# Earlier transposes on the TensorEngine, and a reordered gain product and remainder step on the VectorEngine, in the grouped conv kernel

A Trainium2 kernel in raw Bass, reviewed for correctness before it was run.

## The reference

~~~python
import numpy as np
import jax
import jax.numpy as jnp
def _softmax(x, axis=-1):
    return jax.nn.softmax(x, axis=axis)
def _gelu(x):
    return jax.nn.gelu(x, approximate=True)
def _silu(x):
    return jax.nn.silu(x)
def _sigmoid(x):
    return jax.nn.sigmoid(x)
def _layernorm(x, axis=-1, eps=1e-5):
    m = jnp.mean(x, axis=axis, keepdims=True)
    v = jnp.var(x, axis=axis, keepdims=True)
    return (x - m) / jnp.sqrt(v + eps)
def _scatter_add(tgt, idx, src, axis=0):
    return tgt.at[idx].add(src)
def _segment_sum(src, seg, n):
    return jax.ops.segment_sum(src, seg, n)
kernel_name = 'mk_conv_preact_d1_conv_nchw512_f99206'
def setup_inputs(seed: int = 0):
    np.random.seed(seed)
    _w = jnp.asarray
    def _rec_inputs():
        import jax
        import jax.numpy as jnp
        _gk = jax.random.key(seed)
        x = -8.268e-05 + 0.9999 * jax.random.normal(jax.random.fold_in(_gk, 1), (32, 512, 56, 56), jnp.float32)
        return x
    x = _rec_inputs()
    def _L0_conv_setup():
        import jax, jax.numpy as jnp
        import numpy as np
        N, C, H, W = (32, 512, 56, 56)
        M = 4
        CM = C // M
        K1 = 5
        K2 = 3
        P2 = 512 // 2
        def _dw_conv(f, kern, dil, pad):
            n, cm, h, w = f.shape
            fr = f.reshape(1, n * cm, h, w)
            kr = kern.reshape(n * cm, 1, kern.shape[-2], kern.shape[-1])
            o = jax.lax.conv_general_dilated(fr, kr, window_strides=(1, 1), padding=[(pad, pad), (pad, pad)], rhs_dilation=(dil, dil), feature_group_count=n * cm, dimension_numbers=('NCHW', 'OIHW', 'NCHW'))
            return o.reshape(n, cm, h, w)
        key = jax.random.key(seed)
        ks = jax.random.split(key, 13)
        s = lambda i, shape: jax.random.normal(ks[i], shape, jnp.float32) * 0.05
        return dict(x=jax.random.normal(ks[0], (N, C, H, W), jnp.float32), W_conv=s(1, (CM, C)), b_conv=s(2, (CM,)), wk=s(3, (K1 * K1,)), bk=s(4, (K1 * K1,)), wck=s(5, ()), bck=s(6, ()), wk2=s(7, (K2 * K2,)), bk2=s(8, (K2 * K2,)), wck2=s(9, ()), bck2=s(10, ()), W_fuse=s(11, (P2, CM)), b_fuse=s(12, (P2,)))
    _L0_conv_all = _L0_conv_setup()
    _L0_conv_in = {k: v for k, v in _L0_conv_all.items() if k in ('W_conv', 'b_conv', 'wk', 'bk', 'wck', 'bck', 'wk2', 'bk2', 'wck2', 'bck2', 'W_fuse', 'b_fuse', )}
    del _L0_conv_all
    return {
        "x": x,
        "L0_conv_W_conv": _L0_conv_in["W_conv"],
        "L0_conv_b_conv": _L0_conv_in["b_conv"],
        "L0_conv_wk": _L0_conv_in["wk"],
        "L0_conv_bk": _L0_conv_in["bk"],
        "L0_conv_wck": _L0_conv_in["wck"],
        "L0_conv_bck": _L0_conv_in["bck"],
        "L0_conv_wk2": _L0_conv_in["wk2"],
        "L0_conv_bk2": _L0_conv_in["bk2"],
        "L0_conv_wck2": _L0_conv_in["wck2"],
        "L0_conv_bck2": _L0_conv_in["bck2"],
        "L0_conv_W_fuse": _L0_conv_in["W_fuse"],
        "L0_conv_b_fuse": _L0_conv_in["b_fuse"],
    }
def reference(x, L0_conv_W_conv, L0_conv_b_conv, L0_conv_wk, L0_conv_bk, L0_conv_wck, L0_conv_bck, L0_conv_wk2, L0_conv_bk2, L0_conv_wck2, L0_conv_bck2, L0_conv_W_fuse, L0_conv_b_fuse):
    import jax
    import jax.numpy as jnp
    def _L0_conv_ref(x, W_conv, b_conv, wk, bk, wck, bck, wk2, bk2, wck2, bck2, W_fuse, b_fuse):
        import jax, jax.numpy as jnp
        import numpy as np
        N, C, H, W = (32, 512, 56, 56)
        M = 4
        CM = C // M
        K1 = 5
        K2 = 3
        P2 = 512 // 2
        def _dw_conv(f, kern, dil, pad):
            n, cm, h, w = f.shape
            fr = f.reshape(1, n * cm, h, w)
            kr = kern.reshape(n * cm, 1, kern.shape[-2], kern.shape[-1])
            o = jax.lax.conv_general_dilated(fr, kr, window_strides=(1, 1), padding=[(pad, pad), (pad, pad)], rhs_dilation=(dil, dil), feature_group_count=n * cm, dimension_numbers=('NCHW', 'OIHW', 'NCHW'))
            return o.reshape(n, cm, h, w)
        f = jax.nn.relu(jnp.einsum('nchw,oc->nohw', x, W_conv) + b_conv[None, :, None, None])
        g = jax.nn.relu(x.mean((2, 3)) @ W_conv.T + b_conv)
        kern1 = ((g[:, :, None] * wk + bk) * wck + bck).reshape(N, CM, K1, K1)
        kern2 = ((g[:, :, None] * wk2 + bk2) * wck2 + bck2).reshape(N, CM, K2, K2)
        o1 = _dw_conv(f, kern1, dil=1, pad=(K1 - 1) // 2)
        o2 = _dw_conv(f, kern2, dil=2, pad=2)
        y1 = jnp.einsum('nchw,oc->nohw', o1, W_fuse) + b_fuse[None, :, None, None]
        y2 = jnp.einsum('nchw,oc->nohw', o2, W_fuse) + b_fuse[None, :, None, None]
        return jnp.concatenate([y1, y2], axis=1)
    def _gn(v, G=32, eps=1e-5):
        B_, C_, H_, W_ = v.shape
        g = v.reshape(B_, G, C_ // G, H_, W_)
        m = jnp.mean(g, axis=(2, 3, 4), keepdims=True)
        s = jnp.var(g, axis=(2, 3, 4), keepdims=True)
        return ((g - m) / jnp.sqrt(s + eps)).reshape(v.shape)
    def _ln_c(v, eps=1e-6):
        m = jnp.mean(v, axis=1, keepdims=True)
        s = jnp.var(v, axis=1, keepdims=True)
        return (v - m) / jnp.sqrt(s + eps)
    def _ln_t(v, eps=1e-5):
        m = jnp.mean(v, axis=-1, keepdims=True)
        s = jnp.var(v, axis=-1, keepdims=True)
        return (v - m) / jnp.sqrt(s + eps)
    def _to_tokens(v):
        B_, C_, H_, W_ = v.shape
        return v.reshape(B_, C_, H_ * W_).transpose(0, 2, 1)
    def _from_tokens(t, like):
        B_, C_, H_, W_ = like.shape
        return t.transpose(0, 2, 1).reshape(B_, C_, H_, W_)
    x = x + _L0_conv_ref(_gn(x), L0_conv_W_conv, L0_conv_b_conv, L0_conv_wk, L0_conv_bk, L0_conv_wck, L0_conv_bck, L0_conv_wk2, L0_conv_bk2, L0_conv_wck2, L0_conv_bck2, L0_conv_W_fuse, L0_conv_b_fuse)
    return x
_drawn_inputs = setup_inputs
def setup_inputs(seed=0):
    import zlib
    import numpy as np
    out = dict(_drawn_inputs(seed))
    spreads = {}
    factors = {'L0_conv_b_conv': 3.98,
     'L0_conv_wk': 64.0,
     'L0_conv_bk': 39.633,
     'L0_conv_wk2': 200.0,
     'L0_conv_bk2': 200.0}
    for name, (base, spread) in spreads.items():
        noise = np.random.default_rng([zlib.crc32(name.encode()), seed]).standard_normal(out[name].shape)
        drawn = base * np.exp(spread * noise) if base else spread * noise
        out[name] = jnp.asarray(drawn.astype(out[name].dtype))
    for name, factor in factors.items():
        out[name] = (out[name] * factor).astype(out[name].dtype)
    return out
~~~

## The kernel before

This version passed the check below.

~~~python
from contextlib import ExitStack
import concourse.bass as bass
from concourse import mybir
ALU = mybir.AluOpType
ACT = mybir.ActivationFunctionType
AX = mybir.AxisListType
F32 = mybir.dt.float32
F32R = mybir.dt.float32r
F16 = mybir.dt.float16
U32 = mybir.dt.uint32
P = 128
N, C, H, W = 32, 512, 56, 56
CM = 128
CT = C // P
CPG = 16
EPS = 1e-5
K1, K2 = 5, 3
HALO = 2
HW = H * W
GROUP_ROWS = 8
GROUPS = H // GROUP_ROWS
CHUNK = GROUP_ROWS * W
BAND_ROWS = GROUP_ROWS // 2
BAND = BAND_ROWS * W
TILE_ROWS, TILE_COLS = 4, 28
TILE = TILE_ROWS * TILE_COLS
ROW_BLOCKS = GROUP_ROWS // TILE_ROWS
COL_BLOCKS = W // TILE_COLS
TILES = ROW_BLOCKS * COL_BLOCKS
WIN_ROWS = TILE_ROWS + 2 * HALO
WIN_COLS = TILE_COLS + 2 * HALO
WIN = WIN_ROWS * WIN_COLS
RING = 2 * GROUPS
AHEAD = RING - 1
CHUNKS = N * GROUPS
Y_BANK = (0, 1, 2, 0)
Y_BANK_BAND = (1, 2)
Y_START = 1
BN = 6
Y_STEP = CT
Y_EDGE = CT // 2
Y_IMAGE = Y_STEP * (GROUPS - 1) + 2 * Y_EDGE
O_IMAGE = 2 * GROUPS
VAR_AT, PAIR_AT, GAIN_AT = 2 * CT, 16, P
NORM_STEPS = 10
ODD, EVEN, TAIL = range(3)
SPLIT = 2.0 ** 11
TOP = 2.0 ** 14
XN_MAX = (CPG * HW) ** 0.5
XN_MEAN_MAX = CPG ** 0.5
TINY = 2.0 ** -60
def window(q):
    left, right = TILE_COLS * q - HALO, TILE_COLS * (q + 1) + HALO
    lo, hi = max(left, 0), min(right, W)
    return lo, hi, lo - left, hi - left
def share(b, band_row):
    top = TILE_ROWS * b - HALO
    lo, hi = max(top, band_row), min(top + WIN_ROWS, band_row + BAND_ROWS)
    return lo - band_row, lo - top, hi - lo
def build(nc, x, w_conv, b_conv, wk, bk, wck, bck, wk2, bk2, wck2, bck2, w_fuse, b_fuse, out):
    x_chunks = x.rearrange("n (t p) h w -> n p t (h w)", p=P)
    out_chunks = out.rearrange("n (t p) h w -> n p t (h w)", p=P)
    with ExitStack() as ctx:
        def sb(name, shape, dt=F32):
            return ctx.enter_context(nc.sbuf_tensor(name, shape, dt))
        def bank(name):
            return ctx.enter_context(nc.psum_tensor(name, [P, 512], F32))
        def sem(name):
            return ctx.enter_context(nc.semaphore(name))
        x_ring = sb("x_ring", [P, CT, RING * CHUNK])
        x_hi = sb("x_hi", [P, CT, CHUNK], F32R)
        x_lo = sb("x_lo", [P, CT, CHUNK], F32R)
        f_row = sb("f_row", [P, COL_BLOCKS, ROW_BLOCKS * TILE])
        gft = sb("gft", [P, TILES * CM])
        gain_rows = sb("gain_rows", [P, CM])
        gain_diag = sb("gain_diag", [P, CM])
        scaled_shift = sb("scaled_shift", [P, WIN])
        ft_hi = sb("ft_hi", [P, 2, 2, TILES * CM], F16)
        ft_lo = sb("ft_lo", [P, 2, 2, TILES * CM], F16)
        o_hi = sb("o_hi", [P, 3, 2, BAND], F32R)
        o_lo = sb("o_lo", [P, 3, 2, BAND], F32R)
        band_hi = sb("band_hi", [P, 2, 2, WIN], F16)
        band_lo = sb("band_lo", [P, 2, 2, WIN], F16)
        band_hi_down = sb("band_hi_down", [P, 2, 2, WIN], F16)
        band_f32 = sb("band_f32", [P, 2, 2, WIN])
        shifts = sb("shifts", [P, WIN_ROWS + 2 * HALO, WIN_COLS + 2 * HALO])
        wconv_raw = sb("wconv_raw", [P, C])
        wfuse_raw = sb("wfuse_raw", [P, 2, CM])
        wconv_t = sb("wconv_t", [P, CT, CM])
        wn = sb("wn", [P, CT, CM])
        wn_hi = sb("wn_hi", [P, CT, CM], F32R)
        wn_lo = sb("wn_lo", [P, CT, CM], F32R)
        wfuse_t = sb("wfuse_t", [P, 2, P])
        wfuse_hi = sb("wfuse_hi", [P, 2, P], F32R)
        wfuse_lo = sb("wfuse_lo", [P, 2, P], F32R)
        ident = sb("ident", [P, P])
        group_avg = sb("group_avg", [P, P])
        ones = sb("ones", [P, P])
        T1, T2 = K1 * K1, K2 * K2
        KC = 2 * T1 + 2 * T2 + 4
        taps_row = sb("taps_row", [1, KC])
        taps = sb("taps", [P, KC])
        tap_coef = sb("tap_coef", [P, 2, T1 + T2])
        bconv = sb("bconv", [P, 1])
        bfuse = sb("bfuse", [P, 2])
        stats = sb("stats", [P, CT, GROUPS * BN])
        chan = sb("chan", [P, CT, 2])
        grp = sb("grp", [P, CT, 2])
        dev = sb("dev", [P, CT])
        dev2 = sb("dev2", [P, CT])
        var = sb("var", [P, CT])
        std = sb("std", [P, CT])
        rstd = sb("rstd", [P, CT])
        newton = sb("newton", [P, CT])
        rvec = sb("rvec", [P, CT])
        shift_pair = sb("shift_pair", [P, CT, 2])
        wsq = sb("wsq", [P, C])
        wnorm2 = sb("wnorm2", [P, C // CPG])
        wnorm = sb("wnorm", [P, C // CPG])
        wreach = sb("wreach", [P, 1])
        babs = sb("babs", [P, 1])
        bound = sb("bound", [P, 4])
        tap_abs = sb("tap_abs", [P, 2, T1 + T2])
        f_scale = sb("f_scale", [P, 1])
        tap_scale = sb("tap_scale", [P, 1])
        o_scale = sb("o_scale", [P, 1])
        bias_f = sb("bias_f", [P, 1])
        gain = sb("gain", [P, 1])
        odd_bank = bank("odd_bank")
        even_bank = bank("even_bank")
        f_bank = bank("f_bank")
        ft_bank = bank("ft_bank")
        y_bank = [bank("y_bank0"), bank("y_bank1"), bank("y_bank2")]
        small_bank = bank("small_bank")
        def band_view(b):
            return b[:, 0:2 * BAND].rearrange("p (k r w) -> p k r w", k=2, w=W)
        odd_v, even_v = band_view(odd_bank), band_view(even_bank)
        def band_columns(b):
            return b[:, 0:2 * BAND].rearrange("p (k n) -> p k n", k=2)
        first_loaded = [sem(f"first_loaded{k}") for k in range(GROUPS)]
        x_loaded = sem("x_loaded")
        y_stored = sem("y_stored")
        params_loaded = sem("params_loaded")
        masks_zeroed = sem("masks_zeroed")
        masks_ready = sem("masks_ready")
        setup_mm = sem("setup_mm")
        wconv_ready = sem("wconv_ready")
        wfuse_ready = sem("wfuse_ready")
        wnorm2_ready = sem("wnorm2_ready")
        wnorm_ready = sem("wnorm_ready")
        bands_ready = sem("bands_ready")
        dve_chain = sem("dve_chain")
        norm_step = sem("norm_step")
        stats_done = sem("stats_done")
        chan_ready = sem("chan_ready")
        grp_done = sem("grp_done")
        dev_ready = sem("dev_ready")
        var_ready = sem("var_ready")
        std_ready = sem("std_ready")
        pair_ready = sem("pair_ready")
        pair_done = sem("pair_done")
        wn_ready = sem("wn_ready")
        bias_ready = sem("bias_ready")
        gain_ready = sem("gain_ready")
        gain_done = sem("gain_done")
        gain_rows_ready = sem("gain_rows_ready")
        coef_ready = sem("coef_ready")
        bands2_step = sem("bands2_step")
        bands2_ready = sem("bands2_ready")
        xh_ready = sem("xh_ready")
        xl_ready = sem("xl_ready")
        f_done = sem("f_done")
        f_ready = sem("f_ready")
        t_done = sem("t_done")
        gft_ready = sem("gft_ready")
        fth_ready = sem("fth_ready")
        ftl_ready = sem("ftl_ready")
        odd_done = sem("odd_done")
        even_done = sem("even_done")
        oh_ready = sem("oh_ready")
        ol_ready = sem("ol_ready")
        y_done = sem("y_done")
        y_added = sem("y_added")
        block = ctx.enter_context(nc.Block())
        def slot(n):
            return (n % 2) * HW
        def group_no(n, j):
            return GROUPS * n + j
        def odd_split(n, j):
            return O_IMAGE * n + 2 * j + 2
        def even_split(n, j):
            return O_IMAGE * n + 2 * j + 1
        def y_no(n, j, t):
            return Y_IMAGE * n + Y_STEP * (j - 1) + Y_EDGE + t + 1
        def y_first(n, t):
            return Y_IMAGE * n + t + 1
        def loaded(n, j):
            return 16 * (group_no(n, j) - GROUPS + 1)
        @block.sync
        def _(sp):
            def load(n, j, signal):
                at = (GROUPS * n + j) * CHUNK
                sp.dma_start(x_ring[:, :, at:at + CHUNK],
                             x_chunks[n, :, :, j * CHUNK:(j + 1) * CHUNK]).then_inc(signal, 16)
            load(0, 0, first_loaded[0])
            sp.dma_start(wconv_raw[:, :], w_conv).then_inc(params_loaded, 16)
            sp.dma_start(wfuse_raw[:, :, :], w_fuse.rearrange("(h p) c -> p h c", p=P)).then_inc(params_loaded, 16)
            sp.dma_start(bconv[:, :], b_conv.rearrange("(p a) -> p a", a=1)).then_inc(params_loaded, 16)
            for h in range(2):
                sp.dma_start(bfuse[:, h:h + 1], b_fuse[h * P:(h + 1) * P].rearrange("(p a) -> p a", a=1))\
                    .then_inc(params_loaded, 16)
            at = 0
            for v, size in ((wk, T1), (bk, T1), (wk2, T2), (bk2, T2), (wck, 1), (bck, 1), (wck2, 1), (bck2, 1)):
                sp.dma_start(taps_row[:, at:at + size], v.rearrange("(a n) -> a n", a=1)).then_inc(params_loaded, 16)
                at += size
            for k in range(1, GROUPS):
                load(0, k, first_loaded[k])
            for k in range(GROUPS, AHEAD):
                load(1, k - GROUPS, x_loaded)
                sp.wait_ge(x_loaded, loaded(1, k - GROUPS))
            START = 16 * (AHEAD - GROUPS)
            sp.sem_inc(y_stored, START)
            def store(k, earlier=True):
                n, j = k // GROUPS, k % GROUPS
                if isinstance(k, int) and k == CHUNKS - 1:
                    sp.wait_ge(y_added, Y_START + Y_IMAGE * N)
                else:
                    sp.wait_ge(y_added, Y_START + y_no(n, j + 1, Y_STEP - 1))
                if earlier:
                    sp.wait_ge(y_stored, 16 * k + START)
                    sp.wait_ge(x_loaded, 16 * k + START if loads else START + 16 * (CHUNKS - AHEAD))
                sp.dma_start(out_chunks[n, :, :, bass.ds(j * CHUNK, CHUNK)],
                             x_ring[:, :, bass.ds((k % RING) * CHUNK, CHUNK)]).then_inc(y_stored, 16)
            def load_ahead(k):
                m = k + AHEAD
                sp.dma_start(x_ring[:, :, bass.ds((m % RING) * CHUNK, CHUNK)],
                             x_chunks[m // GROUPS, :, :, bass.ds(m % GROUPS * CHUNK, CHUNK)]).then_inc(x_loaded, 16)
            loads = True
            store(0, earlier=False)
            load_ahead(0)
            with sp.Fori(1, CHUNKS - AHEAD) as k:
                store(k)
                load_ahead(k)
            loads = False
            with sp.Fori(CHUNKS - AHEAD, CHUNKS - 1) as k:
                store(k)
            store(CHUNKS - 1)
            sp.wait_ge(y_stored, START + 16 * CHUNKS)
        @block.gpsimd
        def _(pool):
            pool.memset(ident[:, :], 0.0).then_inc(masks_zeroed, 1)
            pool.memset(shifts[:, :, :], 0.0).then_inc(masks_zeroed, 1)
            pool.memset(group_avg[:, :], 1.0 / CPG).then_inc(masks_zeroed, 1)
            pool.memset(ones[:, :], 1.0).then_inc(masks_ready, 1)
            pool.wait_ge(masks_zeroed, 3)
            pool.affine_select(out=ident[:, :], in_=ident[:, :], compare_op=ALU.not_equal, fill=1.0,
                               base=0, pattern=[[-1, P]], channel_multiplier=1).then_inc(masks_ready, 1)
            inner = shifts[0:TILE, 2 * HALO:2 * HALO + TILE_ROWS, 2 * HALO:2 * HALO + TILE_COLS]
            pool.affine_select(out=inner, in_=inner, compare_op=ALU.not_equal, fill=1.0, base=0,
                               pattern=[[TILE_COLS, TILE_ROWS], [1, TILE_COLS]],
                               channel_multiplier=-1).then_inc(masks_ready, 1)
            ga = group_avg[:, :].rearrange("p (g e) -> p g e", e=CPG)
            pool.affine_select(out=ga, in_=ga, compare_op=ALU.is_ge, fill=0.0, base=0,
                               pattern=[[-CPG, P // CPG], [0, CPG]], channel_multiplier=1).then_inc(masks_zeroed, 1)
            pool.wait_ge(masks_zeroed, 4)
            pool.affine_select(out=ga, in_=ga, compare_op=ALU.is_ge, fill=0.0, base=CPG - 1,
                               pattern=[[CPG, P // CPG], [0, CPG]], channel_multiplier=-1).then_inc(masks_ready, 1)
            def split_x(n, j, at):
                for t in range(CT):
                    pool.wait_ge(xh_ready, CT * group_no(n, j) + t + 1)
                    pool.tensor_tensor(x_lo[:, t, :], x_ring[:, t, bass.ds(at, CHUNK)],
                                       x_hi[:, t, :].bitcast(F32), ALU.subtract).then_inc(xl_ready, 1)
            def image(n, final):
                here, there = pool.snap(slot(n)), pool.snap(slot(n + 1))
                split_x(n, 2, here + 2 * CHUNK)
                with pool.Fori(0, 4) as jj:
                    split_x(n, jj + 3, here + (jj + 3) * CHUNK)
                if not final:
                    split_x(n + 1, 0, there)
                    split_x(n + 1, 1, there + CHUNK)
            split_x(0, 0, 0)
            pool.wait_ge(coef_ready, 1)
            steps = 0
            scaled = scaled_shift[0:TILE, :].rearrange("p (r c) -> p r c", c=WIN_COLS)
            for tap in range(T2):
                dr, dc = 2 * (tap // K2), 2 * (tap % K2)
                view = shifts[0:TILE, dr:dr + WIN_ROWS, dc:dc + WIN_COLS]
                for ab in range(2):
                    acc = band_f32[0:TILE, ab, 1, :].rearrange("p (r c) -> p r c", c=WIN_COLS)
                    coef = tap_coef[0:TILE, ab, T1 + tap:T1 + tap + 1]
                    pool.tensor_scalar(acc if tap == 0 else scaled, view, coef, None, ALU.mult)\
                        .then_inc(bands2_step, 1)
                    steps += 1
                    pool.wait_ge(bands2_step, steps)
                    if tap > 0:
                        ins = pool.tensor_tensor(acc, acc, scaled, ALU.add)
                        ins.then_inc(bands2_step, 1)
                        steps += 1
                        pool.wait_ge(bands2_step, steps)
            pool.memset(scaled_shift[:, 0:1], 0.0).then_inc(bands2_ready, 1)
            split_x(0, 1, CHUNK)
            with pool.Fori(0, N - 1) as n:
                image(n, False)
            image(N - 1, True)
        @block.scalar
        def _(act):
            def root(n):
                act.wait_ge(var_ready, n + 1)
                nc.scalar.activation(std[:, :], var[:, :], ACT.Sqrt).then_inc(std_ready, 1)
            def round_x(at):
                for t in range(CT):
                    nc.scalar.activation(x_hi[:, t, :], x_ring[:, t, bass.ds(at, CHUNK)],
                                         ACT.Copy).then_inc(xh_ready, 1)
            def make_f(g):
                act.wait_ge(f_done, g + 1)
                by_rows = f_bank[:, 0:CHUNK].rearrange("p (r q c) -> p r q c", q=COL_BLOCKS, c=TILE_COLS)
                by_tiles = f_row[:, :, :].rearrange("p q (r c) -> p r q c", c=TILE_COLS)
                nc.scalar.activation(by_tiles, by_rows, ACT.Relu,
                                     bias=bias_f[:, 0:1], scale=f_scale[:, 0:1]).then_inc(f_ready, 1)
            def round_ft(g, parity):
                act.wait_ge(t_done, g + 1)
                nc.scalar.activation(ft_hi[0:TILE, parity, 0, :], ft_bank[0:TILE, :],
                                     ACT.Copy, scale=1.0 / SPLIT).then_inc(fth_ready, 1)
                act.wait_ge(gft_ready, g + 1)
                nc.scalar.activation(ft_hi[0:TILE, parity, 1, :], gft[0:TILE, :],
                                     ACT.Copy, scale=1.0 / SPLIT).then_inc(fth_ready, 1)
            def round_band(b, to):
                nc.scalar.activation(o_hi[:, to, :, :], band_columns(b), ACT.Copy,
                                     scale=o_scale[:, 0:1]).then_inc(oh_ready, 1)
            def step(n, j, parity, here, there, first=False, last=False, norm=None, more=True):
                g = group_no(n, j)
                if not first:
                    act.wait_ge(odd_done, g)
                    round_band(odd_bank, ODD)
                act.wait_ge(even_done, g + 1)
                round_band(even_bank, EVEN)
                if last:
                    if more:
                        act.wait_ge(bias_ready, n + 2)
                        make_f(g + 1)
                    act.wait_ge(odd_done, g + 1)
                    round_band(odd_bank, TAIL)
                    if more:
                        act.wait_ge(x_loaded, loaded(n + 1, 1))
                        round_x(there + CHUNK)
                elif norm is None:
                    make_f(g + 1)
                    round_x(here + (j + 2) * CHUNK)
                else:
                    make_f(g + 1)
                    if norm:
                        act.wait_ge(x_loaded, loaded(n + 1, 0))
                        round_x(there)
                        root(n + 1)
                if more:
                    round_ft(g + 1, parity)
            def image(n, final):
                here, there = act.snap(slot(n)), act.snap(slot(n + 1))
                step(n, 0, 1, here, there, first=True)
                with act.Fori(0, 2) as jj:
                    step(n, 2 * jj + 1, 0, here, there)
                    step(n, 2 * jj + 2, 1, here, there)
                step(n, 5, 0, here, there, norm=not final)
                step(n, 6, 0, here, there, last=True, more=not final)
            act.wait_ge(wnorm2_ready, 1)
            nc.scalar.activation(wnorm[:, :], wnorm2[:, :], ACT.Sqrt).then_inc(wnorm_ready, 1)
            act.wait_ge(first_loaded[0], 16)
            round_x(0)
            root(0)
            act.wait_ge(bias_ready, 1)
            make_f(0)
            act.wait_ge(first_loaded[1], 16)
            round_x(CHUNK)
            round_ft(0, 0)
            with act.Fori(0, N - 1) as n:
                image(n, False)
            image(N - 1, True)
        @block.vector
        def _(dve):
            links = [0]
            def link(ins):
                links[0] += 1
                ins.then_inc(dve_chain, 1)
                dve.wait_ge(dve_chain, links[0])
            nc.vector.memset(newton[:, :], 0.0).then_inc(y_added, Y_START)
            dve.wait_ge(setup_mm, 1)
            link(nc.vector.tensor_copy(taps[:, :], small_bank[:, 0:KC]))
            s = 2 * T1 + 2 * T2
            for at, a0, b0, T, k in ((0, 0, T1, T1, s), (T1, 2 * T1, 2 * T1 + T2, T2, s + 2)):
                nc.vector.tensor_scalar(tap_coef[:, 1, at:at + T], taps[:, a0:a0 + T], taps[:, k:k + 1],
                                        None, ALU.mult)
                link(nc.vector.tensor_scalar(tap_coef[:, 0, at:at + T], taps[:, b0:b0 + T], taps[:, k:k + 1],
                                             taps[:, k + 1:k + 2], ALU.mult, ALU.add))
            link(nc.vector.tensor_tensor(wsq[:, :], wconv_raw[:, :], wconv_raw[:, :], ALU.mult))
            nc.vector.tensor_reduce(wnorm2[:, :], wsq[:, :].rearrange("p (g e) -> p g e", e=CPG),
                                    AX.X, ALU.add).then_inc(wnorm2_ready, 1)
            link(nc.vector.tensor_scalar(babs[:, :], bconv[:, :], -1.0, None, ALU.mult))
            link(nc.vector.tensor_tensor(babs[:, :], babs[:, :], bconv[:, :], ALU.max))
            dve.wait_ge(wnorm_ready, 1)
            link(nc.vector.tensor_reduce(wreach[:, :], wnorm[:, :], AX.X, ALU.add))
            link(nc.vector.tensor_scalar(bound[:, 0:1], wreach[:, :], XN_MEAN_MAX, babs[:, 0:1], ALU.mult, ALU.add))
            link(nc.vector.tensor_scalar(bound[:, 1:2], wreach[:, :], XN_MAX, babs[:, 0:1], ALU.mult, ALU.add))
            link(nc.vector.tensor_scalar(bound[:, 0:1], bound[:, 0:1], 1.0, None, ALU.max))
            link(nc.vector.tensor_scalar(bound[:, 2:3], bound[:, 1:2], bound[:, 0:1], TINY, ALU.mult, ALU.max))
            link(nc.vector.tensor_scalar(tap_abs[:, :, :], tap_coef[:, :, :], -1.0, None, ALU.mult))
            link(nc.vector.tensor_tensor(tap_abs[:, :, :], tap_abs[:, :, :], tap_coef[:, :, :], ALU.max))
            link(nc.vector.tensor_reduce(bound[:, 3:4], tap_abs[:, :, :].rearrange("p a t -> p (a t)"),
                                         AX.X, ALU.max))
            link(nc.vector.tensor_scalar(bound[:, 3:4], bound[:, 3:4], TINY, None, ALU.max))
            link(nc.vector.tensor_scalar(bound[:, 2:4].bitcast(U32), bound[:, 2:4].bitcast(U32), 0x7F800000,
                                         None, ALU.bitwise_and))
            link(nc.vector.reciprocal(bound[:, 0:2], bound[:, 2:4]))
            nc.vector.tensor_scalar(f_scale[:, :], bound[:, 0:1], TOP * SPLIT, None, ALU.mult)
            nc.vector.tensor_scalar(o_scale[:, :], bound[:, 2:3], 1.0 / TOP, bound[:, 3:4], ALU.mult, ALU.mult)
            link(nc.vector.tensor_scalar(tap_scale[:, :], bound[:, 1:2], TOP, None, ALU.mult))
            link(nc.vector.tensor_scalar(o_scale[:, :], o_scale[:, :], 1.0 / TOP, None, ALU.mult))
            nc.vector.tensor_scalar(tap_coef[:, :, :], tap_coef[:, :, :], tap_scale[:, 0:1], None,
                                    ALU.mult).then_inc(coef_ready, 1)
            dve.wait_ge(coef_ready, 1)
            dve.wait_ge(setup_mm, 2)
            nc.vector.tensor_copy(wconv_t[:, :, :],
                                  y_bank[0][:, :].rearrange("p (t o) -> p t o", t=CT)).then_inc(wconv_ready, 1)
            dve.wait_ge(setup_mm, 3)
            link(nc.vector.tensor_copy(wfuse_t[:, :, :], y_bank[1][:, 0:2 * P].rearrange("p (h o) -> p h o", h=2)))
            link(nc.vector.tensor_copy(wfuse_hi[:, :, :], wfuse_t[:, :, :]))
            nc.vector.tensor_tensor(wfuse_lo[:, :, :], wfuse_t[:, :, :], wfuse_hi[:, :, :].bitcast(F32),
                                    ALU.subtract).then_inc(wfuse_ready, 1)
            def channel_stats(at, k, tiles=range(CT)):
                for t in tiles:
                    ins = nc.vector.bn_stats(stats[:, t, bass.ds(BN * k, BN)], x_ring[:, t, bass.ds(at, CHUNK)])
                return ins
            def small(ins, n, k):
                ins.then_inc(norm_step, 1)
                dve.wait_ge(norm_step, NORM_STEPS * n + k)
            def norm_channels(n):
                dve.wait_ge(stats_done, 2 * n + 2)
                nc.vector.memset(newton[:, :], 0.0)
                for t in range(CT):
                    ins = nc.vector.bn_aggr(chan[:, t, :], stats[:, t, :])
                ins.then_inc(chan_ready, 1)
            def norm_deviations(n):
                dve.wait_ge(grp_done, 2 * n + 1)
                small(nc.vector.tensor_copy(grp[:, :, :], small_bank[:, 0:2 * CT].rearrange("p (t s) -> p t s", s=2)),
                      n, 1)
                small(nc.vector.tensor_tensor(dev[:, :], chan[:, :, 0], grp[:, :, 0], ALU.subtract), n, 2)
                nc.vector.tensor_tensor(dev2[:, :], dev[:, :], dev[:, :], ALU.mult).then_inc(dev_ready, 1)
            def norm_variance(n):
                dve.wait_ge(grp_done, 2 * n + 2)
                nc.vector.scalar_tensor_tensor(var[:, :], small_bank[:, VAR_AT:VAR_AT + CT], EPS, grp[:, :, 1],
                                               ALU.add, ALU.add).then_inc(var_ready, 1)
            def norm_factors(n):
                dve.wait_ge(std_ready, n + 1)
                small(nc.vector.reciprocal(rstd[:, :], std[:, :]), n, 3)
                small(nc.vector.tensor_tensor(newton[:, :], rstd[:, :], rstd[:, :], ALU.mult), n, 4)
                small(nc.vector.tensor_tensor(newton[:, :], newton[:, :], var[:, :], ALU.mult), n, 5)
                small(nc.vector.tensor_scalar(newton[:, :], newton[:, :], -0.5, 1.5, ALU.mult, ALU.add), n, 6)
                small(nc.vector.tensor_tensor(rvec[:, :], newton[:, :], rstd[:, :], ALU.mult), n, 7)
                nc.vector.scalar_tensor_tensor(shift_pair[:, :, 0], grp[:, :, 0], -1.0, rvec[:, :],
                                               ALU.mult, ALU.mult)
                nc.vector.tensor_tensor(shift_pair[:, :, 1], dev[:, :], rvec[:, :], ALU.mult).then_inc(pair_ready, 1)
            def norm_weights(n):
                for t in range(CT):
                    ins = nc.vector.tensor_scalar(wn[:, t, :], wconv_t[:, t, :], rvec[:, t:t + 1], None, ALU.mult)
                small(ins, n, 8)
                small(nc.vector.tensor_copy(wn_hi[:, :, :], wn[:, :, :]), n, 9)
                nc.vector.tensor_tensor(wn_lo[:, :, :], wn[:, :, :], wn_hi[:, :, :].bitcast(F32),
                                        ALU.subtract).then_inc(wn_ready, 1)
            def norm_biases(n):
                dve.wait_ge(pair_done, n + 1)
                nc.vector.tensor_scalar(bias_f[:, :], small_bank[:, PAIR_AT:PAIR_AT + 1], bconv[:, 0:1],
                                        f_scale[:, 0:1], ALU.add, ALU.mult).then_inc(bias_ready, 1)
                small(nc.vector.tensor_scalar(gain[:, :], small_bank[:, PAIR_AT + 1:PAIR_AT + 2], bconv[:, 0:1],
                                              0.0, ALU.add, ALU.max), n, 10)
                nc.vector.tensor_scalar(gain_diag[:, :], ident[:, :], gain[:, 0:1], None,
                                        ALU.mult).then_inc(gain_ready, 1)
            def norm_gain(n):
                dve.wait_ge(gain_done, n + 1)
                nc.vector.tensor_copy(gain_rows[:, :], small_bank[:, GAIN_AT:GAIN_AT + CM]).then_inc(gain_rows_ready, 1)
                dve.wait_ge(gain_rows_ready, n + 1)
            for j in range(GROUPS):
                dve.wait_ge(first_loaded[j], 16)
                ins = channel_stats(j * CHUNK, j)
            ins.then_inc(stats_done, 2)
            norm_channels(0)
            norm_deviations(0)
            norm_variance(0)
            norm_factors(0)
            norm_weights(0)
            norm_biases(0)
            norm_gain(0)
            for tap in range(T1):
                dr, dc = tap // K1, tap % K1
                view = shifts[0:TILE, dr:dr + WIN_ROWS, dc:dc + WIN_COLS]
                for ab in range(2):
                    acc = band_f32[0:TILE, ab, 0, :].rearrange("p (r c) -> p r c", c=WIN_COLS)
                    coef = tap_coef[0:TILE, ab, tap:tap + 1]
                    if tap == 0:
                        ins = nc.vector.tensor_scalar(acc, view, coef, None, ALU.mult)
                    else:
                        ins = nc.vector.scalar_tensor_tensor(acc, view, coef, acc, ALU.mult, ALU.add)
                link(ins)
            dve.wait_ge(bands2_ready, 1)
            link(nc.vector.tensor_copy(band_hi[0:TILE, :, :, :], band_f32[0:TILE, :, :, :]))
            nc.vector.tensor_scalar(band_hi_down[0:TILE, :, :, :], band_hi[0:TILE, :, :, :], 1.0 / SPLIT,
                                    None, ALU.mult)
            nc.vector.tensor_tensor(band_lo[0:TILE, :, :, :], band_f32[0:TILE, :, :, :],
                                    band_hi[0:TILE, :, :, :], ALU.subtract).then_inc(bands_ready, 1)
            def rest_of_band(b, to, value):
                dve.wait_ge(oh_ready, value)
                nc.vector.scalar_tensor_tensor(o_lo[:, to, :, :], band_columns(b), o_scale[:, 0:1],
                                               o_hi[:, to, :, :].bitcast(F32),
                                               ALU.mult, ALU.subtract).then_inc(ol_ready, 1)
            def rest_of_ft(g, parity):
                dve.wait_ge(fth_ready, 2 * g + 1)
                gains = gain_rows[0:TILE, :].rearrange("p (a c) -> p a c", a=1).broadcast_to([TILE, TILES, CM])
                nc.vector.scalar_tensor_tensor(ft_lo[0:TILE, parity, 0, :], ft_hi[0:TILE, parity, 0, :], -SPLIT,
                                               ft_bank[0:TILE, :], ALU.mult, ALU.add).then_inc(ftl_ready, 1)
                nc.vector.tensor_tensor(gft[0:TILE, :].rearrange("p (t c) -> p t c", c=CM),
                                        ft_bank[0:TILE, :].rearrange("p (t c) -> p t c", c=CM), gains,
                                        ALU.mult).then_inc(gft_ready, 1)
            def rest_of_gft(g, parity):
                dve.wait_ge(fth_ready, 2 * g + 2)
                nc.vector.scalar_tensor_tensor(ft_lo[0:TILE, parity, 1, :], ft_hi[0:TILE, parity, 1, :], -SPLIT,
                                               gft[0:TILE, :], ALU.mult, ALU.add).then_inc(ftl_ready, 1)
            def add_y(n, j, tiles, at):
                for t in tiles:
                    dve.wait_ge(y_done, y_no(n, j, t))
                    xs = x_ring[:, t, bass.ds(at, CHUNK)]
                    nc.vector.scalar_tensor_tensor(xs, y_bank[Y_BANK[t]][:, 0:CHUNK], bfuse[:, t % 2:t % 2 + 1],
                                                   xs, ALU.add, ALU.add).then_inc(y_added, 1)
            def add_y_band(done, at):
                for h in range(2):
                    dve.wait_ge(y_done, done[h])
                    xs = x_ring[:, h:h + 3:2, bass.ds(at, BAND)]
                    nc.vector.scalar_tensor_tensor(xs, band_columns(y_bank[Y_BANK_BAND[h]]), bfuse[:, h:h + 1],
                                                   xs, ALU.add, ALU.add).then_inc(y_added, 1)
            def next_stats(n, there, k, tiles=range(CT)):
                dve.wait_ge(x_loaded, loaded(n + 1, k))
                return channel_stats(there + k * CHUNK, k, tiles)
            def image(n, final):
                here, there = dve.snap(slot(n)), dve.snap(slot(n + 1))
                rest_of_band(even_bank, EVEN, even_split(n, 0))
                if not final:
                    next_stats(n, there, 0)
                rest_of_ft(group_no(n, 1), 1)
                rest_of_gft(group_no(n, 1), 1)
                add_y_band((y_first(n, 0), y_first(n, 1)), here)
                with dve.Fori(0, 2) as jj:
                    for odd in (1, 0):
                        j = 2 * jj + (1 if odd else 2)
                        at = here + j * CHUNK - BAND
                        rest_of_band(odd_bank, ODD, odd_split(n, j - 1))
                        rest_of_band(even_bank, EVEN, even_split(n, j))
                        if not final:
                            next_stats(n, there, 3 * jj + (1 if odd else 3))
                        add_y(n, j, (0, 1), at)
                        rest_of_ft(group_no(n, j) + 1, 1 - odd)
                        rest_of_gft(group_no(n, j) + 1, 1 - odd)
                        add_y(n, j, (2, 3), at)
                        if not final:
                            ins = next_stats(n, there, 3 * jj + 2, (0, 1) if odd else (2, 3))
                            if not odd:
                                ins.then_inc(stats_done, 1)
                if not final:
                    norm_channels(n + 1)
                rest_of_band(odd_bank, ODD, odd_split(n, 4))
                rest_of_band(even_bank, EVEN, even_split(n, 5))
                if not final:
                    norm_deviations(n + 1)
                    norm_variance(n + 1)
                add_y(n, 5, (0, 1), here + 5 * CHUNK - BAND)
                if not final:
                    norm_factors(n + 1)
                rest_of_ft(group_no(n, 6), 0)
                rest_of_gft(group_no(n, 6), 0)
                if not final:
                    norm_weights(n + 1)
                add_y(n, 5, (2, 3), here + 5 * CHUNK - BAND)
                rest_of_band(odd_bank, ODD, odd_split(n, 5))
                if not final:
                    norm_biases(n + 1)
                rest_of_band(even_bank, EVEN, even_split(n, 6))
                rest_of_band(odd_bank, TAIL, odd_split(n, 6))
                if not final:
                    norm_gain(n + 1)
                add_y(n, 6, range(CT), here + 6 * CHUNK - BAND)
                if not final:
                    rest_of_ft(group_no(n + 1, 0), 0)
                    rest_of_gft(group_no(n + 1, 0), 0)
                add_y_band((y_no(n, GROUPS, 0), y_no(n, GROUPS, 1)), here + HW - BAND)
            rest_of_ft(0, 0)
            rest_of_gft(0, 0)
            with dve.Fori(0, N - 1) as n:
                image(n, False)
            image(N - 1, True)
        @block.tensor
        def _(pe):
            def three(dst, w, m, start, stop):
                nc.tensor.matmul(dst, w[0], m[0], start=start, stop=False)
                nc.tensor.matmul(dst, w[0], m[1], start=False, stop=False)
                return nc.tensor.matmul(dst, w[1], m[0], start=False, stop=stop)
            pe.wait_ge(params_loaded, 16 * 13)
            pe.wait_ge(masks_ready, 4)
            nc.tensor.matmul(small_bank[:, 0:KC], ones[0:1, :], taps_row[:, :], start=True, stop=True)\
                .then_inc(setup_mm, 1)
            for t in range(CT):
                ins = nc.tensor.transpose(y_bank[0][:, t * CM:(t + 1) * CM], wconv_raw[:, t * P:(t + 1) * P],
                                          ident[:, :])
            ins.then_inc(setup_mm, 1)
            for h in range(2):
                ins = nc.tensor.transpose(y_bank[1][:, h * P:(h + 1) * P], wfuse_raw[:, h, :], ident[:, :])
            ins.then_inc(setup_mm, 1)
            def average_channels(n):
                pe.wait_ge(chan_ready, n + 1)
                nc.tensor.matmul(small_bank[:, 0:2 * CT], group_avg[:, :], chan[:, :, :],
                                 start=True, stop=True).then_inc(grp_done, 1)
            def average_deviations(n):
                pe.wait_ge(dev_ready, n + 1)
                nc.tensor.matmul(small_bank[:, VAR_AT:VAR_AT + CT], group_avg[:, :], dev2[:, :],
                                 start=True, stop=True).then_inc(grp_done, 1)
            def conv_of_pair(n):
                pe.wait_ge(pair_ready, n + 1)
                for t in range(CT):
                    ins = nc.tensor.matmul(small_bank[:, PAIR_AT:PAIR_AT + 2], wconv_t[:, t, :], shift_pair[:, t, :],
                                           start=t == 0, stop=t == CT - 1)
                ins.then_inc(pair_done, 1)
            def spread_gain(n):
                pe.wait_ge(gain_ready, n + 1)
                nc.tensor.matmul(small_bank[:, GAIN_AT:GAIN_AT + CM], ones[:, :], gain_diag[:, :],
                                 start=True, stop=True).then_inc(gain_done, 1)
            def conv_in(g):
                if not isinstance(g, int) or g > 0:
                    pe.wait_ge(f_ready, g)
                for t in range(CT):
                    pe.wait_ge(xl_ready, CT * g + t + 1)
                    ins = three(f_bank[:, 0:CHUNK], (wn_hi[:, t, :], wn_lo[:, t, :]),
                                (x_hi[:, t, :], x_lo[:, t, :]), t == 0, t == CT - 1)
                ins.then_inc(f_done, 1)
            def transposes(g):
                pe.wait_ge(f_ready, g + 1)
                for q in range(COL_BLOCKS):
                    for b in range(ROW_BLOCKS):
                        t = ROW_BLOCKS * q + b
                        ins = nc.tensor.transpose(ft_bank[0:TILE, t * CM:(t + 1) * CM],
                                                  f_row[:, q, b * TILE:(b + 1) * TILE], ident[:, :])
                ins.then_inc(t_done, 1)
            def bands(view, band_row, parity, factors=(0, 1), fresh=False):
                pieces = [(a, q, b) for a in factors for q in range(COL_BLOCKS) for b in range(ROW_BLOCKS)
                          if share(b, band_row)[2] > 0]
                for a, q, b in pieces:
                    to_row, win_row, rows = share(b, band_row)
                    lo, hi, c0, c1 = window(q)
                    t = ROW_BLOCKS * q + b
                    dst = view[:, :, to_row:to_row + rows, lo:hi]
                    fh, fl = [v[0:TILE, parity, a, t * CM:(t + 1) * CM] for v in (ft_hi, ft_lo)]
                    bh, bl, bh_down = [v[0:TILE, a, :, :].rearrange("p k (r c) -> p k r c", c=WIN_COLS)
                                       [:, :, win_row:win_row + rows, c0:c1] for v in (band_hi, band_lo, band_hi_down)]
                    first, last = fresh and (a, q, b) == pieces[0], (a, q, b) == pieces[-1]
                    nc.tensor.matmul(dst, fh, bh, start=first, stop=False, skip_group_check=True)
                    nc.tensor.matmul(dst, fh, bl, start=False, stop=False, skip_group_check=True)
                    ins = nc.tensor.matmul(dst, fl, bh_down, start=False, stop=last, skip_group_check=True)
                return ins
            def fuse(n, j, tiles):
                for t in tiles:
                    if t == 0:
                        pe.wait_ge(y_added, Y_START + y_no(n, j, 0) - 1)
                    elif t == 3:
                        pe.wait_ge(y_added, Y_START + y_no(n, j, 0))
                    h = t % 2
                    m = [o[:, ODD:EVEN + 1, t // 2, :] for o in (o_hi, o_lo)]
                    three(y_bank[Y_BANK[t]][:, 0:CHUNK], (wfuse_hi[:, h, :], wfuse_lo[:, h, :]), m,
                          True, True).then_inc(y_done, 1)
            def fuse_band(free, slot):
                for h in range(2):
                    pe.wait_ge(y_added, free[h])
                    m = [o[:, slot, :, :] for o in (o_hi, o_lo)]
                    three(y_bank[Y_BANK_BAND[h]][:, 0:CHUNK], (wfuse_hi[:, h, :], wfuse_lo[:, h, :]), m,
                          True, True).then_inc(y_done, 1)
            def step(n, j, parity, first=False, last=False, norm=False, more=True):
                g = group_no(n, j)
                pe.wait_ge(ftl_ready, 2 * g + 1)
                if not first:
                    bands(odd_v, -BAND_ROWS, parity, (0,))
                bands(even_v, 0, parity, (0,), fresh=first)
                pe.wait_ge(ftl_ready, 2 * g + 2)
                if not first:
                    bands(odd_v, -BAND_ROWS, parity, (1,)).then_inc(odd_done, 1)
                bands(even_v, 0, parity, (1,)).then_inc(even_done, 1)
                if norm:
                    average_channels(n + 1)
                if more:
                    if last:
                        pe.wait_ge(wn_ready, n + 2)
                    conv_in(g + 1)
                if norm:
                    average_deviations(n + 1)
                if not first:
                    pe.wait_ge(ol_ready, odd_split(n, j - 1))
                ins = bands(odd_v, BAND_ROWS, parity, fresh=True)
                if last:
                    ins.then_inc(odd_done, 1)
                    if more:
                        spread_gain(n + 1)
                pe.wait_ge(ol_ready, even_split(n, j))
                if not first:
                    fuse(n, j, range(CT) if last else (0, 1))
                if more:
                    transposes(g + 1)
                if not last:
                    bands(even_v, 2 * BAND_ROWS, parity, fresh=True)
                if first:
                    fuse_band((Y_START + y_first(n, -1),) * 2, EVEN)
                elif last:
                    pe.wait_ge(ol_ready, odd_split(n, j))
                    fuse_band((Y_START + y_no(n, j, 1), Y_START + y_no(n, j, 2)), TAIL)
                else:
                    fuse(n, j, (2, 3))
                if norm:
                    conv_of_pair(n + 1)
            def image(n, final):
                step(n, 0, 0, first=True)
                with pe.Fori(0, 2) as jj:
                    step(n, 2 * jj + 1, 1)
                    step(n, 2 * jj + 2, 0)
                step(n, 5, 1, norm=not final)
                step(n, 6, 0, last=True, more=not final)
            average_channels(0)
            average_deviations(0)
            conv_of_pair(0)
            spread_gain(0)
            pe.wait_ge(wn_ready, 1)
            conv_in(0)
            transposes(0)
            pe.wait_ge(wfuse_ready, 1)
            pe.wait_ge(bands_ready, 1)
            with pe.Fori(0, N - 1) as n:
                image(n, False)
            image(N - 1, True)
_INS = ["x"] + ["L0_conv_" + k for k in
                ("W_conv", "b_conv", "wk", "bk", "wck", "bck", "wk2", "bk2", "wck2", "bck2", "W_fuse", "b_fuse")]
def kernel(**inputs):
    import numpy as _np
    import concourse.bacc as _bacc
    from concourse import mybir as _mybir
    from concourse.bass_utils import run_bass_kernel_spmd as _run
    nc = _bacc.Bacc("TRN2", target_bir_lowering=False, num_devices=1)
    arrays, args = {}, []
    for name in _INS:
        a = _np.ascontiguousarray(inputs[name])
        a = a.reshape(a.shape or (1,))
        arrays[f"in_{name}_dram"] = a
        args.append(nc.dram_tensor(f"in_{name}_dram", a.shape, _mybir.dt.from_np(a.dtype), kind="ExternalInput").ap())
    shape = tuple(inputs["x"].shape)
    args.append(nc.dram_tensor("out_0_dram", shape, _mybir.dt.float32, kind="ExternalOutput").ap())
    build(nc, *args)
    r = _run(nc, [arrays], core_ids=[0])
    return r.results[0]["out_0_dram"]
~~~

## The change

The change shortens the chain from the transposed features to the two fp16 factors that the band matmuls need. The TensorEngine issues `transposes(g + 1)` before it waits for the band remainder and runs the fuse matmuls. The VectorEngine forms the gain product `gft` as soon as `t_done` arrives, beside the ScalarEngine's rounding of the same features, and computes the remainder `ft_lo` afterwards. `rest_of_ft` also moves ahead of `add_y(n, j, (0, 1), at)`, so that the ScalarEngine gets `gft_ready` sooner.

~~~diff
--- before.py
+++ after.py
@@ -510,15 +510,16 @@
                 nc.vector.scalar_tensor_tensor(o_lo[:, to, :, :], band_columns(b), o_scale[:, 0:1],
                                                o_hi[:, to, :, :].bitcast(F32),
                                                ALU.mult, ALU.subtract).then_inc(ol_ready, 1)
             def rest_of_ft(g, parity):
-                dve.wait_ge(fth_ready, 2 * g + 1)
+                dve.wait_ge(t_done, g + 1)
                 gains = gain_rows[0:TILE, :].rearrange("p (a c) -> p a c", a=1).broadcast_to([TILE, TILES, CM])
-                nc.vector.scalar_tensor_tensor(ft_lo[0:TILE, parity, 0, :], ft_hi[0:TILE, parity, 0, :], -SPLIT,
-                                               ft_bank[0:TILE, :], ALU.mult, ALU.add).then_inc(ftl_ready, 1)
                 nc.vector.tensor_tensor(gft[0:TILE, :].rearrange("p (t c) -> p t c", c=CM),
                                         ft_bank[0:TILE, :].rearrange("p (t c) -> p t c", c=CM), gains,
                                         ALU.mult).then_inc(gft_ready, 1)
+                dve.wait_ge(fth_ready, 2 * g + 1)
+                nc.vector.scalar_tensor_tensor(ft_lo[0:TILE, parity, 0, :], ft_hi[0:TILE, parity, 0, :], -SPLIT,
+                                               ft_bank[0:TILE, :], ALU.mult, ALU.add).then_inc(ftl_ready, 1)
             def rest_of_gft(g, parity):
                 dve.wait_ge(fth_ready, 2 * g + 2)
                 nc.vector.scalar_tensor_tensor(ft_lo[0:TILE, parity, 1, :], ft_hi[0:TILE, parity, 1, :], -SPLIT,
                                                gft[0:TILE, :], ALU.mult, ALU.add).then_inc(ftl_ready, 1)
@@ -552,10 +553,10 @@
                         rest_of_band(odd_bank, ODD, odd_split(n, j - 1))
                         rest_of_band(even_bank, EVEN, even_split(n, j))
                         if not final:
                             next_stats(n, there, 3 * jj + (1 if odd else 3))
+                        rest_of_ft(group_no(n, j) + 1, 1 - odd)
                         add_y(n, j, (0, 1), at)
-                        rest_of_ft(group_no(n, j) + 1, 1 - odd)
                         rest_of_gft(group_no(n, j) + 1, 1 - odd)
                         add_y(n, j, (2, 3), at)
                         if not final:
                             ins = next_stats(n, there, 3 * jj + 2, (0, 1) if odd else (2, 3))
@@ -567,12 +568,12 @@
                 rest_of_band(even_bank, EVEN, even_split(n, 5))
                 if not final:
                     norm_deviations(n + 1)
                     norm_variance(n + 1)
+                rest_of_ft(group_no(n, 6), 0)
                 add_y(n, 5, (0, 1), here + 5 * CHUNK - BAND)
                 if not final:
                     norm_factors(n + 1)
-                rest_of_ft(group_no(n, 6), 0)
                 rest_of_gft(group_no(n, 6), 0)
                 if not final:
                     norm_weights(n + 1)
                 add_y(n, 5, (2, 3), here + 5 * CHUNK - BAND)
@@ -700,13 +701,13 @@
                 if last:
                     ins.then_inc(odd_done, 1)
                     if more:
                         spread_gain(n + 1)
+                if more:
+                    transposes(g + 1)
                 pe.wait_ge(ol_ready, even_split(n, j))
                 if not first:
                     fuse(n, j, range(CT) if last else (0, 1))
-                if more:
-                    transposes(g + 1)
                 if not last:
                     bands(even_v, 2 * BAND_ROWS, parity, fresh=True)
                 if first:
                     fuse_band((Y_START + y_first(n, -1),) * 2, EVEN)
~~~

## The check

The check is the build for the chip, then a run in the instruction-level simulator with its race detector on. The run must end, and the outputs must be finite and agree with the reference within bounds. The ways it can end:

A. it passes
B. a data race: two accesses to the same memory (SBUF, PSUM or DRAM) that nothing orders, a PSUM bank conflict among them
C. a semaphore race: a wait that different increments can meet, or an increment or clear that is not ordered with a wait and can change what the wait sees
D. deadlock or hang: instructions wait on each other for ever, whether the build finds the cycle, the simulator stops, or the run times out
E. NaN or inf turns up in an output or on the way
F. wrong values: finite, but they differ from the reference by more than the check allows
G. a read of memory that was never written or still holds another tile's data, or an access out of bounds
H. the build refuses the kernel: no space, an operand or instruction that the hardware rules do not allow, or a check of the builder such as low-precision accumulation
I. the chip stops the program with an error

## The review, before the run

**`ft_bank` readers (least trusted).** Three instructions read this bank for group g: ScalarE's `ft_hi[..., 0, :]` activation, VectorE's `gft` product and VectorE's `ft_lo`.

Before the change, both VectorE reads stood behind `dve.wait_ge(fth_ready, 2 * g + 1)`, which ScalarE raises when its own read completes. The three reads were therefore strictly ordered.

Now the `gft` product follows only `dve.wait_ge(t_done, g + 1)`. ScalarE's read follows only `act.wait_ge(t_done, g + 1)`. The first later link between the two engines is `fth_ready` or `gft_ready`, and both come after these reads. Nothing orders the pair.

Both take partitions 0:112 and all 512 columns, so they share the bank and all four quadrants. Each streams 512 elements, roughly half a microsecond, and one semaphore can release both.

They are both reads, so no value depends on their order. The Trainium skill's "PSUM — Partial Sum Buffer" page, however, counts ScalarE-read against VectorE-read on one bank and quadrant as a collision. Elsewhere the kernel orders every pair of accesses by different engines to one bank: `oh_ready` for the odd and even banks, `f_ready` for `f_bank`, `y_added` for the y banks, and the norm chain for `small_bank`. The earlier pass therefore does not show that the check tolerates such a pair. The remaining doubt is whether the detector counts read against read.

**`ft_bank` overwrite: safe.** Step g begins with `ftl_ready` at 2g+1 and 2g+2. The first follows `gft` and `ft_lo` on VectorE and, through `fth_ready`, ScalarE's read. `transposes(g + 1)` comes later in that step.

**`ft_hi`/`ft_lo` parity: safe.** Group (n,6) and group (n+1,0) both use parity 0. In the last step the moved `transposes(g + 1)` still follows `bands(odd_v, BAND_ROWS, ...)`, and no bands follow it. In other steps the later even bands read the opposite parity from the one being filled.

**`gft`, single buffer: safe.** `rest_of_gft(g)` waits for `fth_ready >= 2g+2`, so ScalarE has read the old `gft` before VectorE rewrites it. VectorE's own read of the new product is ordered through `gft_ready` and `fth_ready`.

**`gain_rows`: safe.** `rest_of_ft(group_no(n, 6), 0)` still precedes `norm_gain(n + 1)`, and group (n+1,0) still follows it.

**`f_row`: safe.** `transposes(g + 1)` waits for `f_ready >= g+2`. `make_f(g + 2)` needs a `conv_in` that is later in PE order.

**Deadlock, middle steps: none found.** VectorE now waits for `t_done = g+2` before `add_y(0, 1)`. PE issues those transposes before `fuse(0, 1)`, needing only `make_f(g + 1)`. ScalarE reaches it after `even_done` and `f_done`, with no wait on `add_y`. VectorE's later `fth_ready` wait needs only ScalarE's first activation.

**Deadlock, step 5: none found.** `root(n + 1)` needs `var_ready`, and `norm_variance` still precedes `rest_of_ft`. `norm_factors` comes later, but the `pair_ready` it raises is needed only by `conv_of_pair` at the end of the step.

**Deadlock, step 6: none found.** `make_f` needs `bias_ready`. VectorE raises it before the `gain_ready` that PE has already awaited in `spread_gain`.

**y banks and x ring: safe.** Tile 3 still waits for tile 0's add before reusing bank 0. The y instructions keep their order and counts. `ol_ready` still guards the fuse operands and the fresh write of `even_bank`.

**Semaphores: safe.** `t_done` gains a second waiter but keeps one producer and one increment per group. `fth_ready` and `ftl_ready` keep two per group, and `gft_ready` one.

**Shapes and numerics: safe.** Operands, dtypes and formulas are unchanged. VectorE takes one PSUM tensor per instruction. No new unwritten memory is read.

Chances: A 27%, B 65%, C 1%, D 2%, E 0.5%, F 2%, G 0.5%, H 1%, I 1%.

Forecast: B

## The result

The version failed with a data race.

~~~text
PsumBankConflict: PSUM bank conflict (core 0): DVE READ(ft_bank) and the earlier Activation READ(ft_bank) both use PSUM bank 3, partitions 0-31, and nothing orders them: the earlier instruction is Activation instruction #12 and engine DVE is only synchronized with Activation instructions through #7. Two engines may not access one 2048-byte PSUM bank within the same 32-partition quadrant at the same time, reads included and whether or not their bytes overlap (here partitions 0-111 on Activation and 0-111 on DVE): the bank is one single-ported RAM per partition and the hardware does not arbitrate. On trn2 the NEFF runs to completion and NRT reports TRAINIUM_NC_ERROR_TYPE_PSUM_COLLISION (NRT_EXEC_COMPLETED_WITH_ERR, code 1004), a colliding read can return corrupted data and a colliding Activation or DVE write is mostly dropped; measured for every pairing of a PE write, an Activation read or write and a DVE read or write in one block, clean across quadrants and across banks. Order the two with a semaphore wait, or put them on different banks. (neuron-cc's scheduler fences such pairs, in a pass concourse does not run; Tile serializes the accesses to each PSUM bank.)
Prior Instruction I-591 : ACT Activation wait:S[t_done]>=1 out=[dt.float16@ft_hi_set:[[2048, 112], [1, 512]]] in=[dt.float32@ft_bank_set:[[512, 112], [1, 512]], 0, 0.00048828125, 0] func=ActivationFunctionType.Copy  update:S[fth_ready]++1
Current Instruction I-1209 : DVE TensorTensor wait:S[t_done]>=1 out=[dt.float32@gft_set:[[512, 112], [1, 512]]] in=[dt.float32@ft_bank_set:[[512, 112], [1, 512]], dt.float32@gain_rows_set:[[128, 112], [0, 4], [1, 128]]] op=AluOpType.mult  update:S[gft_ready]++1
~~~

## The repair

A later version passed the same check. Against the failing version:

~~~diff
--- before.py
+++ after.py
@@ -511,12 +511,11 @@
                                                o_hi[:, to, :, :].bitcast(F32),
                                                ALU.mult, ALU.subtract).then_inc(ol_ready, 1)
             def rest_of_ft(g, parity):
-                dve.wait_ge(t_done, g + 1)
+                dve.wait_ge(fth_ready, 2 * g + 1)
                 gains = gain_rows[0:TILE, :].rearrange("p (a c) -> p a c", a=1).broadcast_to([TILE, TILES, CM])
                 nc.vector.tensor_tensor(gft[0:TILE, :].rearrange("p (t c) -> p t c", c=CM),
                                         ft_bank[0:TILE, :].rearrange("p (t c) -> p t c", c=CM), gains,
                                         ALU.mult).then_inc(gft_ready, 1)
-                dve.wait_ge(fth_ready, 2 * g + 1)
                 nc.vector.scalar_tensor_tensor(ft_lo[0:TILE, parity, 0, :], ft_hi[0:TILE, parity, 0, :], -SPLIT,
                                                ft_bank[0:TILE, :], ALU.mult, ALU.add).then_inc(ftl_ready, 1)
             def rest_of_gft(g, parity):
~~~

## Which parts matter

Each of these was run through the same check:

- only the part of the repair at lines 514 to 514 (from `dve.wait_ge(t_done, g + 1)`) of the failing version: passed the check
- only the part of the repair at lines 519 to 519 (from `dve.wait_ge(fth_ready, 2 * g + 1)`) of the failing version: failed with a data race, as before

## Why

**The fault.** The change puts `dve.wait_ge(t_done, g + 1)` at the head of `rest_of_ft`. The `gft` product, which reads all of `ft_bank[0:TILE, :]`, comes next, before the wait on `fth_ready`. On ScalarE, `round_ft` reads the same bank after `act.wait_ge(t_done, g + 1)`. The transposes' semaphore releases both readers, and neither waits for the other.

The link from ScalarE back to VectorE is `fth_ready`, raised when the ScalarE read completes. VectorE now waits for it only after its own read. The link from VectorE to ScalarE is `gft_ready`, and ScalarE waits for it only after its read. Neither link can order the two reads.

**The message, counted out.** Both printed instructions wait for `S[t_done]>=1`, so this is group 0: `round_ft(0, 0)` and `rest_of_ft(0, 0)`, ahead of the image loop.

ScalarE's instructions in code order are:
- the `wnorm` square root (#1);
- `round_x(0)` (#2 to #5);
- `root(0)` (#6);
- `make_f(0)` (#7);
- `round_x(CHUNK)` (#8 to #11);
- the `ft_hi` rounding (#12).

`transposes(0)` waits for `f_ready`, which `make_f(0)` raises. `t_done` therefore tells VectorE of ScalarE only "through #7", and the conflicting read is #12. Both numbers match the message.

Both accesses cover partitions 0-111 of bank 3. The checker counts two unordered reads by different engines on one bank and quadrant as a conflict.

**Why the earlier version passed.** There, `dve.wait_ge(fth_ready, 2 * g + 1)` stood before both VectorE reads of the bank. `fth_ready` rises twice per group in ScalarE's program order, so 2g+1 is reached only when group g's first `ft_hi` rounding, the one that reads `ft_bank`, has completed.

**The repair.** Replacing the wait at line 514 with `dve.wait_ge(fth_ready, 2 * g + 1)` puts `gft` behind ScalarE's read again. That part alone passed. It cures the fault, because it adds the missing order between the two engines. The price is that the product no longer runs beside the rounding.

`t_done` need not be awaited as well, because ScalarE waited for it before raising `fth_ready`.

Removing the second wait, at line 519, is clean-up: once line 514 holds the same value, that wait is redundant. That part alone failed with a data race, as before. In that variant `ft_lo` would also read `ft_hi` without waiting for its writer, but the run does not say whether that second hazard was reported.

**Not involved.** The repaired version keeps three other pieces of the change, and it passed:
- `gft` computed before `ft_lo`;
- `rest_of_ft` ahead of `add_y(n, j, (0, 1), at)` and `add_y(n, 5, (0, 1), ...)`;
- `transposes(g + 1)` before the `ol_ready` wait and `fuse`.

**Not settled.** The printed message names group 0 alone, so nothing printed shows the pair in later groups. The code gives them the same missing order. Nor does any run show how far the two reads would overlap in time, or whether the repaired order is faster than the original one.

## On a chip

Yes, by the measurements below, if the two reads overlap in time. The Trainium skill's "PSUM — Partial Sum Buffer" page reports ScalarE-read against VectorE-read on one bank and quadrant as measured: the run ends with status 1004, and colliding reads mostly get wrong data. That they would overlap here rests on both waiting for `t_done` and is not run; for group 0, VectorE builds the 25-tap bands before its read, so that pair may well miss each other.

## The review in hindsight

The review chose the right letter for the right reason. The deciding step was "The first later link between the two engines is `fth_ready` or `gft_ready`, and both come after these reads", together with the remark that the two reads share the bank and all four quadrants.

"They are both reads, so no value depends on their order" is right as written, since it speaks of order. Overlap is another matter: the page it goes on to cite says colliding reads return wrong data.

It left 27% on a pass, with the doubt "whether the detector counts read against read". The page's inclusion of reads against reads pointed the other way, and its own observation that the kernel orders every other pair of engines on a bank left the earlier pass as no evidence for tolerance. It did not single out group 0, where counting ScalarE's instructions up to `make_f(0)` shows how little `t_done` carries.

The lines it closed as safe agree with the repaired version, which keeps the moved transposes and the moved `rest_of_ft` and passes.

## What to carry to other kernels

When a wait is swapped for an earlier one, list everything the old wait ordered, not only the data the next instruction consumes. Here `fth_ready` guarded `ft_hi` and also kept VectorE's reads of a PSUM bank behind ScalarE's. Two engines released by the same semaphore are not ordered with each other by that semaphore. Treat two unordered reads of one PSUM bank and quadrant by different engines as a conflict: order them, for example with a semaphore wait, or put them in separate banks or quadrants.
